# Window attention plus top-6 mixture-of-experts layer with a shared expert

A Trainium2 kernel in raw Bass, and a series of changes to it. Each change is traced through the code, then its result is given.

The kernel normalises 2048 tokens, routes each to six of sixteen experts and starts to scatter the rows from GpSimd into `xs_dram`, ordered by `slot_i`, while the tensor, scalar and vector engines work through the twelve units of the shared expert. A loop over 111 tiles then loads rows through the `xg` ring, runs the expert matmuls with the activations on the scalar engine and the weighting on the vector engine, and stores results from the `y_s` ring. Most of window attention runs on the vector engine between the tiles. GpSimd gathers the stored results by `slot_i` into seven places, and GpSimd (`own_sum`) or the vector engine (`add_results`) adds them into `yacc`. Explicit semaphores order everything: `y_sb` and `put` for results and their stores, `got`, `pool_added` and `added` for gathers and sums, and `rows_ok`, `top_ok` and `done_ok` for the tables read out of the PSUM bank `misc[0]`.

## The inputs

The reference program's inputs, by name, type and shape:

~~~text
L0_attn_x: float32 [2, 1024, 256]
L0_attn_qkv_w: float32 [16, 48]
L0_attn_conv_w0: float32 [8, 1, 3, 3]
L0_attn_conv_b0: float32 [8]
L0_attn_conv_w1: float32 [8, 1, 3, 3]
L0_attn_conv_b1: float32 [8]
L0_attn_proj_w: float32 [16, 16]
L0_attn_proj_b: float32 [16]
L0_attn_ln_w: float32 [16]
L0_attn_ln_b: float32 [16]
L0_ffn_gate_weight: float32 [16, 256]
L0_ffn_e_score_correction_bias: float32 [16]
L0_ffn_gate_proj: float32 [16, 176, 256]
L0_ffn_up_proj: float32 [16, 176, 256]
L0_ffn_down_proj: float32 [16, 256, 176]
L0_ffn_shared_gate_w: float32 [352, 256]
L0_ffn_shared_up_w: float32 [352, 256]
L0_ffn_shared_down_w: float32 [256, 352]
~~~

## The kernel

This version passes the check below. Parts that the changes do not touch are left out, as marked.

~~~python
from contextlib import ExitStack
import concourse.bass as bass
from concourse import mybir
F32 = mybir.dt.float32
F32R = mybir.dt.float32r
I32 = mybir.dt.int32
ALU = mybir.AluOpType
ACT = mybir.ActivationFunctionType
AX = mybir.AxisListType
P = 128
B = 2
ROWS = 1024
H = 256
KT = H // P
T = B * ROWS
C = 16
TOK = H // C
WIN = 8
HD = C // 2
NE = 16
TOP = 6
I = 176
HALF = I // 2
SI = 2 * I
NBLK = 4
BT = T // NBLK
TILES = BT // P
SHARED = -(-SI // P)
UNITS = SHARED * NBLK
UP = 2 * KT * P
WTILE = UP + H
LN_EPS = 1e-5
COMBO = 3 * HD * P
NT = T * TOP // P + NE - 1
RT = NT + 1
KEEP = 8
REC = KT * 2 * I + 2 * H
XW = H + NE
RING = 7
LEAD = 4
LANES = 6
FLIGHT_AHEAD, FLIGHT = 2, 3
PACED = 40
YRING = 4
WINDOW_OPS = (41, 41, 41, 41)
AHEAD = 11
SENT_BY = 32
MARKS = (5, 9, 12, 14, 15, 16)
PARTS = 7
READY = {0: MARKS[0] * TOP, MARKS[0] * TOP - NE + 1: MARKS[1] * TOP, MARKS[1] * TOP - NE + 1: TOK * TOP}
DONE = {first: min(mark * TOP + NE - 1, NT) for first, mark in zip((0,) + MARKS[1:], MARKS[1:])}
C_QKV, C_PROJ, C_GATE = 0, 3 * C, 4 * C
C_ROW = C_GATE + KT * NE
R_BIAS, R_LNW, R_LNB, R_PB, R_CW, R_CB = 0, NE, NE + C, NE + 2 * C, NE + 3 * C, NE + 3 * C + 6 * HD
CONSTS = C_ROW + R_CB + 1
WARM_UP, KEEP_WARM = 22, 10
VISITS = C // 2
SHARED_NORMS = range(4, VISITS)
LTS = 4
ROWS_AT = 6
QKV_JOBS = B * WIN * 2
EARLY_JOBS = QKV_JOBS // 2
FIRST_JOBS = 6
LO_POOL = 2
SILS = 3
ROUTE_PLAN = {-1: 23, 0: 1, 1: 18, 2: 14, 3: 12, 4: 12}
HEADS_PLAN = {7: 1, 8: 2, 9: 2, 10: 1, 11: 1}
TAIL = NE - 2
XCHUNKS = ((0, 4), (4, 10), (10, 16))
OUT_CHUNKS = ((0, 4), (4, 8), (8, 12), (12, 15), (15, 16))
ATTX_AT = {40: ((0, 0),), 41: ((0, 1),), 42: ((0, 2),), 43: ((0, 3),), 44: ((1, 0),), 45: ((1, 1),), 46: ((1, 2),), 47: ((1, 3),),
           65: ((2, 0),), 66: ((2, 1),), 67: ((2, 2),), 68: ((2, 3),), 84: ((3, 0), (3, 1)), 85: ((3, 2), (3, 3))}
TRANSPOSES_AT = {50: (0,), 51: (1,), 52: (2,), 53: (3,), 54: (4,), 55: (5,), 56: (6,), 57: (7,),
                 87: (8, 9), 88: (10, 11), 89: (12, 13), 90: (14, 15)}
XN_AT = 87
XN_OUT_AT = 32
FULL = T * TOP // P
PADS_AT = 2
PROJECTIONS_AT = {91 + j: (j,) for j in range(8)}
PROJECTION_WEIGHTS_AT = range(85, 89)
NORM_AT = 100
GROUPS = ((0, 3), (3, 6), (6, 9), (9, 12), (12, 14), (14, 15), (15, 16))
WIDE = 3
FETCHES = tuple((first, last, k) for first, last in GROUPS for k in range(TOP))
FEW, PLACES = 4, 7
COUNTED = 4
OWN = COUNTED * TOP
TOPS_AT, COUNTS_AT = 8, 10
def place_of(n):
    return n % FEW if n < OWN else n % PLACES
def before_at(n):
    return next((m for m in range(n - 1, -1, -1) if place_of(m) == place_of(n)), None)
def fetched(n):
    return sum(last - first for first, last, _ in (FETCHES[m] for m in range(n + 1) if place_of(m) == place_of(n)))
def quota_until(t):
    return min(sum(WINDOW_OPS) - AHEAD, 7 * min(t, SENT_BY) // 4 + (19 * max(t - SENT_BY, 0) + 9) // 10)
def attention_quota(t):
    return quota_until(t + 1) - quota_until(t)
def late_jobs(s):
    if s not in range(5):
        return (), (), ()
    n = FIRST_JOBS + 2 * s
    return (n,), (), (n + 1,)
def on_vector(n):
    return n >= EARLY_JOBS and n % 4 == 3
def job(n):
    if n < EARLY_JOBS:
        return 0, n // 2, n % 2
    return 1, n % WIN, (n - EARLY_JOBS) // WIN
class Tally:
    def __init__(self):
        self.n = 0
    def add(self, k=1):
        self.n += k
    def value(self):
        return self.n
def build(nc, x, wall, wexp, consts, out):
    ctx = ExitStack()
    with ctx:
        cursor = [16512]
        def at(name, shape, dt=F32, offset=None):
            size = 4
            for n in shape[1:]:
                size *= n
            if offset is None:
                offset = cursor[0]
                cursor[0] += -(-size // 32) * 32
            return nc.alloc_sbuf_tensor_at(name, shape, dt, offset=offset)
        def sem(name):
            return ctx.enter_context(nc.semaphore(name))
        xn_dram = nc.dram_tensor("xn_dram", [T, H], F32).ap()
        xs_dram = nc.dram_tensor("xs_dram", [(NT + 1) * P, XW], F32).ap()
        yacc = at("yacc", [P, TOK * H])
        prod_at = cursor[0]
        prod = at("prod", [P, 2, HD * P])
        upto_c = at("upto_c", [P, NE, TOK], F32R, prod_at + 1792 * 4)
        sc = at("sc", [P, HD * P])
        cst = at("cst", [P, CONSTS])
        ident = at("ident", [P, P])
        mask8 = at("mask8", [P, WIN])
        stats = at("stats", [P, TOK, 6])
        mv = at("mv", [P, TOK, 2])
# ... lines 143 to 210 left out
        guA = [ctx.enter_context(nc.psum_tensor(f"gate{i}", [P, BT], F32)) for i in range(2)]
        guB = [ctx.enter_context(nc.psum_tensor(f"up{i}", [P, BT], F32)) for i in range(2)]
        ps_y = ctx.enter_context(nc.psum_tensor("ps_y", [P, TILES * H], F32))
        misc = [ctx.enter_context(nc.psum_tensor(f"misc{i}", [P, 512], F32)) for i in range(2)]
        x_in = [sem(f"x_in{i}") for i in range(len(XCHUNKS))]
        cst_in, xn_out = sem("cst_in"), sem("xn_out")
        tail_zeros, pads_ok, pad_zeros = sem("tail_zeros"), sem("pads_ok"), sem("pad_zeros")
        xn_in, out_sp, out_act, w_in, tail_in = sem("xn_in"), sem("out_sp"), sem("out_act"), sem("w_in"), sem("tail_in")
        raw_in = [sem(f"raw_in{i}") for i in range(SHARED)]
        sent = [sem(f"sent{i}") for i in range(LANES)]
        xg_in = [sem(f"xg_in{i}") for i in range(RING)]
        put = [sem(f"put{i}") for i in range(YRING)]
        got = [sem(f"got{i}") for i in range(PLACES)]
        added, pool_added = sem("added"), sem("pool_added")
        rows_at = sem("rows_at")
        tops_ok, tops_ps, top_ok, last_ps, done_ok = sem("tops_ok"), sem("tops_ps"), sem("top_ok"), sem("last_ps"), sem("done_ok")
        masks, zeros, gen, stat = sem("masks"), sem("zeros"), sem("gen"), sem("stat")
        rstd_ok, shift_ok, xn_ok, xn_odd = sem("rstd_ok"), sem("shift_ok"), sem("xn_ok"), sem("xn_odd")
        proj_ok, gw_ok, blk_ok, tp, hi_ok, lo_ok = sem("proj_ok"), sem("gw_ok"), sem("blk_ok"), sem("tp"), sem("hi_ok"), sem("lo_ok")
        lt_ps, lt_sb, both_ok, logit_ps, sig_ok = sem("lt_ps"), sem("lt_sb"), sem("both_ok"), sem("logit_ps"), sem("sig_ok")
        qkv_ps, qkv_ok, qkv_odd = sem("qkv_ps"), sem("qkv_ok"), sem("qkv_odd")
        tables, tri_ok, sel_ok, prefix_ps, ediag_ok, erow_ps, rows_ok = (
            sem("tables"), sem("tri_ok"), sem("sel_ok"), sem("prefix_ps"), sem("ediag_ok"), sem("erow_ps"), sem("rows_ok"))
        slots_ok, weights_ok, norm_ok = sem("slots_ok"), sem("weights_ok"), sem("norm_ok")
# ... lines 235 to 249 left out
        Z = qkv[:, 4096:8192]
        xn2 = qkv[:, 8192:12288]
        SC, VAL, PAIR, GS, GR, BEAT, EIGHT, SUM, ONE, TWO = 0, 256, 512, 896, 960, 1024, 1280, 1408, 1536, 1792
        MORE, SAME, COUNT = 512, 768, 1024
        prodf = prod[:, :, :].rearrange("p a b -> p (a b)")
        def area(a, n):
            return prodf[:, a:a + n]
        def ce(a):
            return area(a, 256).rearrange("p (c e) -> p c e", e=NE)
        def lane_runs():
            return [(slice(32 * a + b, 32 * a + 32, 2), b, slice(a, 64, 4)) for a in range(4) for b in range(B)]
        def by_lane(table, b, r):
            return table[ROWS * b:ROWS * (b + 1), :].rearrange("(c r) w -> r c w", c=C)[r]
        places = [gat[:, i, :] for i in range(FEW - 1)] + [spare[:, :], sc[:, 0:WIDE * H]] + [prod[:, i, H:H + WIDE * H] for i in range(2)]
        def bank(n):
            return (misc[1][:, :], ps_y[:, 0:2 * H], ps_y[:, 2 * H:4 * H])[n % 3]
        def normed(engine, n):
            both = sum(m in SHARED_NORMS for m in range(n + 1))
            engine.wait_ge(xn_ok, 2 * (n + 1) - both)
            if n in SHARED_NORMS:
                engine.wait_ge(xn_odd, both)
        def lt_bank(n):
            return (guA[0], guA[1], guB[0], guB[1])[n % LTS][0:2 * NE, 0:2 * P]
        def job_bank(n):
            if FIRST_JOBS <= n < EARLY_JOBS:
                return misc[1][:, :]
            if n < FIRST_JOBS:
                return (misc[1][:, :], ps_y[:, 0:2 * H], ps_y[:, 2 * H:4 * H])[n % 3]
            return (misc[1][:, :], misc[0][:, :], ps_y[:, 0:2 * H], ps_y[:, 2 * H:4 * H])[n % 4]
# ... lines 279 to 284 left out
        def rounds(t, later):
            return t + later + 3
        def landed(engine, lanes, n):
            for i, lane in enumerate(lanes):
                if len(range(i, n, LANES)):
                    engine.wait_ge(lane, 16 * len(range(i, n, LANES)))
        def zero_tiles(engine, t0, t1, done):
            engine.dma_start(xs_dram[t0 * P:t1 * P, :].rearrange("(t p) w -> p t w", p=P),
                             zrow[:, :].unsqueeze(1).to_broadcast([P, t1 - t0, XW])).then_inc(done, 16)
        def zero_pads(engine, queue, quads):
            engine.wait_ge(pads_ok, 1)
            engine.wait_ge(tail_zeros, 16)
            regs = [engine.alloc_register(f"pad_at{quads[0]}_{i}") for i in range(4)]
            for e in quads:
                queue.load(regs, pad_row[0:1, e:e + 4])
                for reg in regs:
                    row0 = queue.snap(reg, min_val=0, max_val=NT * P)
                    engine.dma_start(xs_dram[bass.ds(row0, P), :], zrow[:, :]).then_inc(pad_zeros, 16)
        def zeros_left(engine):
            engine.wait_ge(tail_zeros, 16)
            engine.wait_ge(pad_zeros, 16 * NE)
# ... lines 306 to 311 left out
        def store_out(engine, i, b, done):
            c0, c1 = OUT_CHUNKS[i]
            engine.wait_ge(norm_ok, (c1 - 1) // TILES + 1)
            engine.wait_ge(pool_added, min(OWN, TOP * sum(first < c1 for first, _ in GROUPS)))
            if TOP * sum(first < c1 for first, _ in GROUPS) > OWN:
                engine.wait_ge(added, TOP * sum(first < c1 for first, _ in GROUPS) - OWN)
            for run, b_of, r in lane_runs():
                if b_of == b:
                    engine.dma_start(out[b].rearrange("(c r) w -> r c w", c=C)[r, c0:c1, :],
                                     yacc[run, c0 * H:c1 * H].rearrange("p (c w) -> p c w", w=H)).then_inc(done, 16)
        block = ctx.enter_context(nc.Block())
        @block.sync
        def _(sp):
            for n in range(len(XCHUNKS)):
                load_x(sp, n, 0)
                if n == 1:
                    sp.dma_start(cst[:, :], consts).then_inc(cst_in, 16)
            for m in range(SHARED):
                sp.dma_start(raw[:, m, :], wall[m]).then_inc(raw_in[m], 16)
            sp.wait_ge(zeros, 1)
            zero_tiles(sp, FULL, NT + 1, tail_zeros)
            for e in range(TAIL):
                sp.dma_start(wrec[:, e * REC:(e + 1) * REC], wexp[:, e * REC:(e + 1) * REC]).then_inc(w_in, 16)
            zero_pads(sp, nc.sync, range(0, NE // 2, 4))
            sp.wait_ge(d_ok, UNITS)
            sp.wait_ge(erow_ps, 1)
            sp.wait_ge(rows_ok, 2)
            sp.wait_ge(weights_ok, 1)
            sp.wait_ge(done_ok, 1)
            sp.wait_ge(m_ok, UNITS)
            sp.dma_start(wrec[:, TAIL * REC:], wexp[:, TAIL * REC:]).then_inc(tail_in, 16)
            sp.wait_ge(qkv_ps, QKV_JOBS - WIN)
            def load_tile(t):
                if t in READY:
                    landed(sp, sent, READY[t])
                if t >= RING:
                    sp.wait_ge(mid_ok, t - RING + 1)
                sp.dma_start(xg[:, t % RING, :], xs_dram[t * P:(t + 1) * P, :]).then_inc(xg_in[t % RING], 16)
            def store_tile(t):
                sp.wait_ge(y_sb, t + 1)
                sp.dma_start(xs_dram[t * P:(t + 1) * P, 0:H], y_s[:, t % YRING, :]).then_inc(put[t % YRING], 16)
            for t in range(LEAD):
                load_tile(t)
            for t in range(NT + 3):
                if t + LEAD < NT:
                    load_tile(t + LEAD)
                if t >= 3:
                    store_tile(t - 3)
                if t - XN_OUT_AT in range(2 * 4):
                    run, b, r = lane_runs()[t - XN_OUT_AT]
                    sp.dma_start(by_lane(xn_dram, b, r), xw[run, :, 0:H]).then_inc(xn_out, 16)
                if XN_AT <= t < XN_AT + 2 * 4:
                    sp.wait_ge(attx_ok, 16)
                    sp.wait_ge(xn_out, 16 * 8)
                    run, b, r = lane_runs()[t - XN_AT]
                    sp.dma_start(xn2[run, :], xn_dram[ROWS * b:ROWS * (b + 1), :].rearrange("(k m) w -> k (m w)", m=TOK)[r]
                                 ).then_inc(xn_in, 16)
            for i in range(len(OUT_CHUNKS)):
                store_out(sp, i, 0, out_sp)
            sp.wait_ge(out_sp, 16 * 4 * len(OUT_CHUNKS))
            for i in range(YRING):
                sp.wait_ge(put[i], 16 * len(range(i, NT, YRING)))
        @block.gpsimd
        def _(pool):
            nc.gpsimd.memset(ident[:, :], 0.0).then_inc(gen, 1)
            nc.gpsimd.memset(mask8[:, :], 1.0).then_inc(gen, 1)
            nc.gpsimd.memset(expo[:, :], -0.5).then_inc(gen, 1)
            nc.gpsimd.memset(zrow[:, :], 0.0).then_inc(zeros, 1)
            pool.wait_ge(gen, 3)
            nc.gpsimd.affine_select(out=ident[:, :], in_=ident[:, :], compare_op=ALU.not_equal, fill=1.0, base=0,
                                    pattern=[[-1, P]], channel_multiplier=1).then_inc(masks, 1)
            nc.gpsimd.affine_select(out=mask8[:, :], in_=mask8[:, :], compare_op=ALU.is_ge, fill=0.0, base=0,
                                    pattern=[[-C, WIN]], channel_multiplier=1).then_inc(gen, 1)
            pool.wait_ge(gen, 4)
            nc.gpsimd.affine_select(out=mask8[:, :], in_=mask8[:, :], compare_op=ALU.is_ge, fill=0.0, base=C - 1,
                                    pattern=[[C, WIN]], channel_multiplier=-1).then_inc(masks, 1)
            def power(q):
                c0, c1 = XCHUNKS[q]
                pool.wait_ge(stat, q + 1)
                nc.gpsimd.tensor_tensor(rstd[:, c0:c1], mv[:, c0:c1, 1], expo[:, 0:c1 - c0], ALU.pow).then_inc(rstd_ok, 1)
                pool.wait_ge(rstd_ok, q + 1)
                nc.gpsimd.tensor_tensor(mv[:, c0:c1, 0], mv[:, c0:c1, 0], rstd[:, c0:c1], ALU.mult).then_inc(shift_ok, 1)
            def split_lo(m):
                pool.wait_ge(wsplit_hi, m + 1)
                nc.gpsimd.tensor_tensor(w_lo[:, m, :], raw[:, m, :], w_hi[:, m, :].bitcast(F32), ALU.subtract
                                        ).then_inc(wsplit_lo, 1)
            def split_hi(m):
                pool.wait_ge(raw_in[m], 16)
                nc.gpsimd.tensor_copy(w_hi[:, m, :], raw[:, m, :]).then_inc(wsplit_hi, 1)
            def lo(u):
                pool.wait_ge(ihi_ok, u + 1)
                nc.gpsimd.tensor_tensor(in_lo[:, u % SILS, :], sil[:, u % SILS, :], in_hi[:, u % 2, :].bitcast(F32), ALU.subtract
                                        ).then_inc(ilo_ok, 1)
            nc.gpsimd.memset(prod[:, 1, 0:P], 1.0).then_inc(gen, 1)
            nc.gpsimd.memset(seg[:, :], 1.0).then_inc(gen, 1)
            nc.gpsimd.iota(lane_f[:, :], [[0, 1]], base=0, channel_multiplier=1,
                           allow_small_or_imprecise_dtypes=True).then_inc(tables, 1)
            pool.wait_ge(gen, 6)
            nc.gpsimd.affine_select(out=prod[:, 1, P:2 * P], in_=prod[:, 1, 0:P], compare_op=ALU.is_ge, fill=0.0, base=-1,
                                    pattern=[[1, P]], channel_multiplier=-1).then_inc(tables, 1)
            nc.gpsimd.memset(seg[:, :].rearrange("p (c e) -> p c e", e=NE)[:, :, 0:1], 0.0).then_inc(tables, 1)
            for q in range(len(XCHUNKS)):
                power(q)
# ... lines 415 to 418 left out
            for u in range(LO_POOL):
                lo(u)
            pool.wait_ge(pad_zeros, 16 * NE)
            normed(pool, VISITS - 1)
            pool.wait_ge(weights_ok, 1)
            for n in range(TOK * TOP):
                c, k = divmod(n, TOP)
                if n % (4 * TOP) == 0:
                    pool.wait_ge(slots_ok, c // 4 + 1)
                landed_one = n - (FLIGHT_AHEAD if n < PACED else FLIGHT)
                if landed_one >= 0:
                    pool.wait_ge(sent[landed_one % LANES], 16 * (landed_one // LANES + 1))
                if (n - PACED) * 3 // 5 > 0:
                    pool.wait_ge(mid_ok, (n - PACED) * 3 // 5)
                o = c * KEEP + k
                nc.gpsimd.indirect_dma_start(xs_dram[0:DONE[max(d for d in DONE if d <= c)] * P, :],
                                             bass.IndirectOffsetOnAxis(slot_i[:, o:o + 1], 0), xw[:, c, :], None
                                             ).then_inc(sent[n % LANES], 16)
            def stored(c):
                for i in range(YRING):
                    pool.wait_ge(put[i], 16 * len(range(i, DONE[c], YRING)))
            def own_sum(n):
                first, last, _ = FETCHES[n]
                acc = yacc[:, first * H:last * H]
                pool.wait_ge(got[place_of(n)], 16 * fetched(n))
                if n:
                    pool.wait_ge(pool_added, n)
                nc.gpsimd.tensor_tensor(acc, acc, places[place_of(n)][:, 0:(last - first) * H], ALU.add).then_inc(pool_added, 1)
            landed(pool, sent, TOK * TOP)
            nc.gpsimd.tensor_scalar(slot_i[:, :], slot_i[:, :], float(XW), None, ALU.mult).then_inc(rows_at, 1)
            pool.wait_ge(rows_at, 1)
            pool.wait_ge(y_ok, NBLK)
            pool.wait_ge(done_ok, 1)
            counted = [nc.gpsimd.value_load(done_row[0:1, g:g + 1], min_val=YRING + 1, max_val=NT) for g in range(COUNTED)]
            for n, (first, last, k) in enumerate(FETCHES):
                if k == 0 and n < OWN:
                    pool.wait_ge(y_sb, counted[n // TOP])
                    nc.gpsimd.tensor_tensor(expo[:, 0:1], expo[:, 1:2], expo[:, 2:3], ALU.mult)
                elif k == 0 and first in DONE:
                    stored(first)
                if before_at(n) is not None and before_at(n) < OWN:
                    pool.wait_ge(pool_added, before_at(n) + 1)
                elif before_at(n) is not None:
                    pool.wait_ge(added, before_at(n) + 1 - OWN)
                elif n >= FEW:
                    pool.wait_ge(att_ok, 2 * B)
                for c in range(first, last):
                    o, there = c * KEEP + k, (c - first) * H
                    nc.gpsimd.indirect_dma_start(places[place_of(n)][:, there:there + H], None,
                                                 xs_dram[0:DONE[max(d for d in DONE if d <= first)] * P, :].rearrange("r (w o) -> (r w) o", o=1),
                                                 bass.IndirectOffsetOnAxis(slot_i[:, o:o + 1], 0)).then_inc(got[place_of(n)], 16)
                if 1 <= n < OWN:
                    own_sum(n - 1)
                if n == OWN - 1:
                    own_sum(n)
        @block.scalar
        def _(act):
            def split_hi(m):
                act.wait_ge(raw_in[m], 16)
                nc.scalar.activation(w_hi[:, m, :], raw[:, m, :], ACT.Copy).then_inc(wsplit_hi, 1)
            def norm(n):
                act.wait_ge(shift_ok, [q for q in range(len(XCHUNKS)) if XCHUNKS[q][0] <= 2 * n][-1] + 1)
                for c in (2 * n,) if n in SHARED_NORMS else (2 * n, 2 * n + 1):
                    nc.scalar.activation(xw[:, c, 0:H], yacc[:, c * H:(c + 1) * H], ACT.Identity, bias=mv[:, c, 0:1],
                                         scale=rstd[:, c:c + 1]).then_inc(xn_ok, 1)
            def high(n):
                act.wait_ge(tp, n + 1)
                nc.scalar.activation(xT_hi[:, :, 2 * n * P:(2 * n + 2) * P].rearrange("p k (c l) -> p c k l", c=2),
                                     bank(n).rearrange("p (c k l) -> p c k l", c=2, k=KT), ACT.Copy).then_inc(hi_ok, 1)
            def logits_out(n):
                act.wait_ge(lt_ps, n + 1)
                if n >= LTS:
                    act.wait_ge(logit_ps, n - LTS + 1)
                nc.scalar.activation(lt[:, n % LTS, :], lt_bank(n), ACT.Copy).then_inc(lt_sb, 1)
            def qkv_store(n):
                bt, i, jh = job(n)
# ... lines 495 to 499 left out
            def exponentials(b):
                act.wait_ge(sub_ok, b + 1)
                nc.scalar.activation(sc[:, :], sc[:, :], ACT.Exp, scale=HD ** -0.5).then_inc(exp_ok, 1)
            def silu(u):
                act.wait_ge(g_ps, u + 1)
                if u >= SILS:
                    act.wait_ge(d_ok, u - SILS + 1)
                nc.scalar.activation(sil[:, u % SILS, :], guA[u % 2][:, :], ACT.Silu).then_inc(sil_ok, 1)
            def hi(u):
                if u >= 2:
                    act.wait_ge(d_ok, u - 1)
                act.wait_ge(m_ok, u + 1)
                nc.scalar.activation(in_hi[:, u % 2, :], sil[:, u % SILS, :], ACT.Copy).then_inc(ihi_ok, 1)
            load_x(act, 0, 1)
            act.wait_ge(zeros, 1)
# ... lines 515 to 531 left out
            act.wait_ge(logit_ps, VISITS)
            nc.scalar.activation(area(SC, 256), misc[0][:, 0:TOK * NE], ACT.Sigmoid).then_inc(sig_ok, 1)
            for u in range(UNITS):
                first, second, last = late_jobs(u - 2)
# ... lines 536 to 546 left out
            zeros_left(act)
            act.wait_ge(rows_ok, 2)
            for n in range(EARLY_JOBS, QKV_JOBS):
                if not on_vector(n):
                    qkv_store(n)
            def columns(t):
                if t - 3 in EXP_AT:
                    act.wait_ge(xt_sb, t)
                act.wait_ge(second_ps, rounds(t, -2))
                nc.scalar.activation(xgT[:, t % 2, :], guB[t % 2][:, 0:H], ACT.Copy).then_inc(xt_sb, 1)
            def gate(t):
                act.wait_ge(first_ps, t + 1)
                if t >= 2:
                    act.wait_ge(mid_ok, t - 1)
                nc.scalar.activation(gate_s[:, t % 2, :], guA[t % 2][:, 0:I], ACT.Silu).then_inc(gate_ok, 1)
            def middle(t):
                if t in EXP_AT:
                    act.wait_ge(it_sb, t)
                act.wait_ge(first_ps, t + 3)
                nc.scalar.activation(interT[:, t % 2, :], ps_y[0:HALF, t % 2 * 2 * H + H:(t % 2 + 1) * 2 * H], ACT.Copy).then_inc(it_sb, 1)
            def result(t):
                if t + 2 in EXP_AT and t:
                    act.wait_ge(y_sb, t)
                act.wait_ge(second_ps, rounds(t, 3))
                if t >= YRING:
                    act.wait_ge(put[t % YRING], 16 * (t // YRING))
                elif t == 0:
                    act.wait_ge(qkv_ps, QKV_JOBS)
                nc.scalar.activation(y_s[:, t % YRING, :], ps_y[:, t % 2 * 2 * H:t % 2 * 2 * H + H], ACT.Copy).then_inc(y_sb, 1)
            def late_step(t):
                for b, piece in ATTX_AT.get(t, ()):
                    bt, br = divmod(b, 2)
                    if (b, piece) == (0, 0):
                        act.wait_ge(xn_out, 16 * 8)
                        landed(act, sent, TOK * TOP)
                    act.wait_ge(att_ok, b + 1)
                    src = qkv[:, b * COMBO:b * COMBO + HD * P]
                    dst = xrow[:, bt * 2048:(bt + 1) * 2048].rearrange("p (i j r d) -> p r d i j", i=WIN, j=16, r=2)[:, br]
                    if br == 0:
                        src = src.rearrange("p (d i j) -> p d i j", d=HD, i=WIN)
                    else:
                        src = src.rearrange("p (d j i) -> p d i j", d=HD, i=WIN)
                    some = slice(2 * piece, 2 * piece + 2)
                    nc.scalar.activation(dst[:, some], src[:, some], ACT.Copy).then_inc(attx_ok, 1)
                for j in TRANSPOSES_AT.get(t, ()):
                    bt, i = divmod(j, WIN)
                    act.wait_ge(at_ps, j + 1)
                    for l in range(2):
                        src = misc[j % 2][:, 0:2 * P].rearrange("p (h c a l) -> p l h c a", h=2, a=4, l=2)[:, l]
                        dst = qkv[:, 0:4096].rearrange("p (v a h l e c b) -> p v e b l h c a", v=4, a=4, h=2, l=2, e=2, b=B
                                                       )[:, i % 4, i // 4, bt, l]
                        last_copy = nc.scalar.activation(dst, src, ACT.Identity, bias=row[:, R_CB:R_CB + 1])
                    last_copy.then_inc(at_sb, 1)
                if t == NORM_AT:
                    act.wait_ge(var_ok, 1)
                    nc.scalar.activation(prod[:, 0, 0:2 * P], mx[:, :, :].rearrange("p h t -> p (h t)"), ACT.Sqrt).then_inc(dev_ok, 1)
                for j in PROJECTIONS_AT.get(t, ()):
                    act.wait_ge(z_ps, j + 1)
                    nc.scalar.activation(xrow[:, j * 512:(j + 1) * 512], misc[j % 2][:, :], ACT.Square).then_inc(sq_ok, 1)
            act.wait_ge(qkv_ps, QKV_JOBS - WIN)
            act.wait_ge(d_ok, UNITS)
# ... lines 608 to 613 left out
                    middle(t - 2)
                if t in EXP_AT:
                    exponentials(EXP_AT[t])
                else:
                    if t >= 3:
                        result(t - 3)
                    if t + 2 < NT:
                        columns(t + 2)
                late_step(t)
            for i in range(len(OUT_CHUNKS)):
                store_out(act, i, 1, out_act)
            act.wait_ge(out_act, 16 * 4 * len(OUT_CHUNKS))
        @block.tensor
        def _(pe):
            pe.wait_ge(masks, 1)
            for _ in range(WARM_UP):
                nc.tensor.matmul(guA[0][:, 0:P], ident[:, :], ident[:, :], start=True, stop=True)
            def transposes(n):
                if n >= 3:
# ... lines 633 to 658 left out
            def qkv_job(n):
# ... lines 660 to 669 left out
                if n == EARLY_JOBS + 1:
                    pe.wait_ge(rows_ok, 2)
                    pe.wait_ge(done_ok, 1)
                if n == EARLY_JOBS + 2:
                    pe.wait_ge(y_ok, NBLK)
                if before >= 0:
                    if on_vector(before):
                        pe.wait_ge(qkv_odd, (before - EARLY_JOBS) // 4 + 1)
                    else:
                        pe.wait_ge(qkv_ok, before + 1 - max(before + 1 - EARLY_JOBS, 0) // 4)
                for q, (xs, ws) in enumerate(((xT_hi, blk_hi), (xT_lo, blk_hi), (xT_hi, blk_lo))):
                    last = nc.tensor.matmul(job_bank(n)[:, 0:3 * C * WIN], xs[:, jh, 2 * i + bt:T:16], ws[:, :], start=(q == 0), stop=(q == 2))
# ... lines 682 to 691 left out
                    last = nc.tensor.matmul(misc[0][:, wide + n * NE:wide + (n + 1) * NE], all1[:, :], upto_c[:, :, mark - 1],
                                            start=True, stop=True, skip_group_check=True)
                last.then_inc(prefix_ps, 1)
            def expert_rows():
                pe.wait_ge(ediag_ok, 1)
                nc.tensor.matmul(misc[0][:, 384:512], all1[:, :], ediag[:, :], start=True, stop=True,
                                 skip_group_check=True).then_inc(erow_ps, 1)
            def column_tops():
                pe.wait_ge(tops_ok, 1)
                pe.wait_ge(rows_ok, 2)
                nc.tensor.transpose(misc[0][0:TOK, 0:P], tops[:, :], ident[:, :]).then_inc(tops_ps, 1)
            def tops_in_row():
                pe.wait_ge(top_ok, 1)
                nc.tensor.matmul(misc[0][0:1, P:P + TOK], top[:, :], ident[0:TOK, 0:TOK], start=True, stop=True,
                                 skip_group_check=True).then_inc(last_ps, 1)
            def gate_up(u, between):
                tile, b = u % SHARED, u // SHARED
                if u >= 2:
                    pe.wait_ge(m_ok, u - 1)
# ... lines 711 to 772 left out
            def columns(t):
                pe.wait_ge(xg_in[t % RING], 16 * (t // RING + 1))
                if t >= 2:
                    pe.wait_ge(xt_sb, t - 1)
                for k in range(KT):
                    last = nc.tensor.transpose(guB[t % 2][:, k * P:(k + 1) * P], xg[:, t % RING, k * P:(k + 1) * P], ident[:, :])
                return last
# ... lines 780 to 857 left out
        def _(dve):
            mine = Tally()
            def do(ins):
                ins.then_inc(step, 1)
                mine.add()
            def settle(but=0):
                dve.wait_ge(step, mine.value() - but)
            def tt(o, a, b, op, but=0):
                settle(but)
                do(nc.vector.tensor_tensor(o, a, b, op))
# ... lines 868 to 885 left out
            def norm(n):
                dve.wait_ge(shift_ok, [q for q in range(len(XCHUNKS)) if XCHUNKS[q][0] <= 2 * n][-1] + 1)
                c = 2 * n + 1
                nc.vector.tensor_scalar(xw[:, c, 0:H], yacc[:, c * H:(c + 1) * H], rstd[:, c:c + 1], mv[:, c, 0:1], ALU.mult, ALU.add
                                        ).then_inc(xn_odd, 1)
            def sum_of_both():
                dve.wait_ge(masks, 1)
                nc.vector.tensor_tensor(both[:, :], ident[0:2 * NE, 0:NE], ident[0:2 * NE, NE:2 * NE], ALU.add).then_inc(both_ok, 1)
# ... lines 894 to 934 left out
            def dispatch_constants():
                dve.wait_ge(tables, 3)
                do(nc.vector.tensor_copy(all1[:, :], prod[:, 1, 0:P]))
                do(nc.vector.tensor_copy(begins[:, 0, 0:NE], zrow[:, 0:NE]))
                nc.vector.tensor_copy(tri[:, :], prod[:, 1, P:2 * P]).then_inc(tri_ok, 1)
# ... lines 940 to 954 left out
            def eights(values):
                settle()
                for c in range(TOK):
                    do(nc.vector.max(area(EIGHT + c * KEEP, KEEP), values[:, c, :]))
                    if c % 4 == 3:
                        yield
            def routing():
# ... lines 962 to 1061 left out
                yield
                def every(ap, n):
                    return ap[:, n * NE:(n + 1) * NE].unsqueeze(1).to_broadcast([P, TOK, NE])
                dve.wait_ge(weights_ok, 1)
# ... lines 1066 to 1113 left out
                settle()
                nc.vector.tensor_scalar(ediag[:, :], ident[:, :], one, None, ALU.mult).then_inc(ediag_ok, 1)
                yield
            def tile_experts():
                dve.wait_ge(weights_ok, 1)
                dve.wait_ge(erow_ps, 1)
                nc.vector.tensor_scalar(w_row[:, :], misc[0][0:1, 384:384 + RT], float(REC), None, ALU.mult).then_inc(rows_ok, 1)
                nc.vector.tensor_scalar(e_row[:, :], misc[0][0:1, 384:384 + RT], float(H), None, ALU.add).then_inc(rows_ok, 1)
            def column_max():
                dve.wait_ge(tops_ps, 1)
                nc.vector.tensor_reduce(top[:, :], misc[0][0:TOK, 0:P], AX.X, ALU.max).then_inc(top_ok, 1)
            def tiles_done():
                dve.wait_ge(last_ps, 1)
                groups = last_f[0:1, 0:COUNTED]
                do(nc.vector.tensor_reduce(groups, misc[0][0:1, P:P + COUNTED * WIDE].rearrange("p (g c) -> p g c", c=WIDE), AX.X, ALU.max))
                settle()
                do(nc.vector.tensor_scalar(last_i[:, :], groups, P - 1.0, None, ALU.add))
                settle()
                do(nc.vector.tensor_scalar(last_i[:, :], last_i[:, :], 7, None, ALU.logical_shift_right))
                settle()
                nc.vector.tensor_scalar(done_row[:, :], last_i[:, :], float(YRING), None, ALU.add).then_inc(done_ok, 1)
            def mult(u):
                dve.wait_ge(u_ps, u + 1)
                dve.wait_ge(sil_ok, u + 1)
                nc.vector.tensor_tensor(sil[:, u % SILS, :], guB[u % 2][:, :], sil[:, u % SILS, :], ALU.mult).then_inc(m_ok, 1)
            def lo(u):
                dve.wait_ge(ihi_ok, u + 1)
                nc.vector.tensor_tensor(in_lo[:, u % SILS, :], sil[:, u % SILS, :], in_hi[:, u % 2, :].bitcast(F32), ALU.subtract
                                        ).then_inc(ilo_dve, 1)
# ... lines 1143 to 1165 left out
            def qkv_store(n):
# ... lines 1167 to 1171 left out
                last.then_inc(qkv_odd, 1)
            def keys(ap, d):
                return ap.rearrange("p (d w k) -> p d k w", d=HD, k=WIN)[:, d]
            def attention():
# ... lines 1176 to 1184 left out
                    def score(d, but):
                        to = s if d == 0 else prod[:, d % 2, :]
                        qd = q.rearrange("p (d w q) -> p d w q", d=HD, q=WIN)[:, d]
                        tt(to.rearrange(kwq, k=WIN, q=WIN), qd.unsqueeze(1).to_broadcast([P, WIN, 16, WIN]),
                           keys(k, d).unsqueeze(3).to_broadcast([P, WIN, 16, WIN]), ALU.mult, but)
# ... lines 1190 to 1251 left out
            def middle(t, weight):
                dve.wait_ge(gate_ok, t + 1)
                nc.vector.scalar_tensor_tensor(inter_s[:, t % 2, :], guA[t % 2][:, I:2 * I], xg[:, t % RING, bass.ds(weight, 1)],
                                               gate_s[:, t % 2, :], ALU.mult, ALU.mult).then_inc(mid_ok, 1)
            def tile_columns(t):
                dve.wait_ge(xt_sb, t)
                dve.wait_ge(second_ps, rounds(t, -2))
                nc.vector.tensor_copy(xgT[:, t % 2, :], guB[t % 2][:, 0:H]).then_inc(xt_sb, 1)
            def tile_middle(t):
                if t:
                    dve.wait_ge(it_sb, t)
                dve.wait_ge(first_ps, t + 3)
                nc.vector.tensor_copy(interT[:, t % 2, :], ps_y[0:HALF, t % 2 * 2 * H + H:(t % 2 + 1) * 2 * H]).then_inc(it_sb, 1)
            def tile_result(t):
                if t:
                    dve.wait_ge(y_sb, t)
                dve.wait_ge(second_ps, rounds(t, 3))
                if t >= YRING:
                    dve.wait_ge(put[t % YRING], 16 * (t // YRING))
                nc.vector.tensor_copy(y_s[:, t % YRING, :], ps_y[:, t % 2 * 2 * H:t % 2 * 2 * H + H]).then_inc(y_sb, 1)
            Zt = Z.rearrange("p (t c) -> p t c", c=C)
            var = mx[:, :, :].rearrange("p h t -> p (h t)")
            dev, newton = prod[:, 0, 0:2 * P], prod[:, 1, 0:2 * P]
            def projected(j):
                dve.wait_ge(sq_ok, j + 1)
                nc.vector.tensor_tensor(Zt[:, 32 * j:32 * j + 32, :], misc[j % 2][:, :].rearrange("p (t c) -> p t c", c=C),
                                        row[:, R_LNW:R_LNW + C].unsqueeze(1).to_broadcast([P, 32, C]), ALU.mult).then_inc(z_sb, 1)
                do(nc.vector.tensor_reduce(var[:, 32 * j:32 * j + 32],
                                           xrow[:, j * 512:(j + 1) * 512].rearrange("p (t c) -> p t c", c=C), AX.X, ALU.add))
            def normalise():
# ... lines 1282 to 1297 left out
                for b in range(NBLK):
# ... lines 1299 to 1305 left out
                    settle()
                    dve.wait_ge(pool_added, min(OWN, TOP * sum(first < (b + 1) * TILES for first, _ in GROUPS)))
                    dve.wait_ge(added, sums.value())
                    nc.vector.tensor_tensor(acc, acc, part.rearrange("p t c -> p c t"), ALU.add).then_inc(norm_ok, 1)
                    parts.add()
                    yield
            sums, parts = Tally(), Tally()
            def add_results(n):
                first, last, _ = FETCHES[n]
                acc = yacc[:, first * H:last * H]
                dve.wait_ge(got[place_of(n)], 16 * fetched(n))
                if sums.value():
                    dve.wait_ge(added, sums.value())
                if parts.value():
                    dve.wait_ge(norm_ok, parts.value())
                nc.vector.tensor_tensor(acc, acc, places[place_of(n)][:, 0:(last - first) * H], ALU.add).then_inc(added, 1)
                sums.add()
            route = routing()
            heads = attention()
            for u in range(-1, UNITS):
# ... lines 1326 to 1329 left out
                if u > LO_POOL:
                    lo(u - 1)
                if u == UNITS - 1:
                    lo(u)
                if u >= SHARED + 1 and (u - 1) % SHARED == 0:
                    y_sum(u // SHARED - 1)
                if u == ROWS_AT + 2:
                    assert next(route, None) is None
                    tile_experts()
                if u == TOPS_AT + 2:
                    column_max()
                for _ in range(HEADS_PLAN.get(u, 0)):
                    next(heads)
            y_sum(NBLK - 1)
            tiles_done()
            zeros_left(dve)
            for i in range(EARLY_JOBS // 4):
                qkv_store(EARLY_JOBS + 4 * i + 3)
                next(heads)
# ... lines 1349 to 1352 left out
            sets = [[dve.alloc_register(f"weight_of{s}_{i}") for i in range(4)] for s in range(2)]
            dve.wait_ge(rows_ok, 2)
            for t in range(NT):
                if t % 4 == 0:
# ... lines 1357 to 1363 left out
                    if t >= 3:
                        tile_result(t - 3)
                    tile_columns(t + 2)
                for _ in range(attention_quota(t)):
                    next(heads)
                if t in PROJECTION_WEIGHTS_AT:
                    next(weights, None)
                for j in PROJECTIONS_AT.get(t - 1, ()):
                    projected(j)
                if t >= NORM_AT:
                    next(late)
            assert next(heads, None) is None
            for i, _ in enumerate(late):
                if i % 2:
                    add_results(OWN + sums.value())
            for n in range(OWN + sums.value(), len(FETCHES)):
                add_results(n)
EXP_AT = {next(t for t in range(1, NT) if quota_until(t - 1) >= sum(WINDOW_OPS[:b]) + 17 - AHEAD): b for b in range(2 * B)}
def kernel(**inputs):
# ... lines 1383 to 1386 left out
    def tiles_up(w):
        w = np.concatenate([w, np.zeros((-len(w) % P, H), w.dtype)])
        return w.reshape(-1, P, KT, P).transpose(0, 3, 2, 1)
    def tiles_down(w):
        w = np.concatenate([w, np.zeros((-len(w) % P, H), w.dtype)])
        return w.reshape(-1, P, H)
# ... lines 1393 to 1404 left out
    bias = np.tile(np.concatenate([a["L0_attn_conv_b0"], a["L0_attn_conv_b1"]]), WIN)[:, None]
    gate = a["L0_ffn_gate_weight"].T.reshape(KT, P, NE).transpose(1, 0, 2).reshape(P, KT * NE)
    consts = np.ascontiguousarray(np.concatenate(
        [np.tile(a["L0_attn_qkv_w"], (WIN, 1)), np.tile(a["L0_attn_proj_w"], (WIN, 1)), gate,
# ... lines 1409 to 1411 left out
    args = [nc.dram_tensor(k, v.shape, mybir.dt.from_np(v.dtype), kind="ExternalInput").ap() for k, v in arrays.items()]
    o = nc.dram_tensor("out", (B, ROWS, H), F32, kind="ExternalOutput").ap()
# ... lines 1414 to 1417 left out
~~~

## The check

Each version is built for the chip and then run in the instruction-level simulator with its race detector on. The run must end, and the outputs must be finite and agree with the reference within bounds. A version can fail by a data race (a PSUM bank conflict among them), a semaphore race, a deadlock, NaN or inf, wrong values, a read of memory that it has not written, or a refusal by the build. The simulator fills memory that was never written with NaN and refuses most reads of bytes that still belong to an earlier tile.

## Change 1, to the kernel above

~~~diff
--- before.py
+++ after.py
@@ -222,7 +222,6 @@
         put = [sem(f"put{i}") for i in range(YRING)]
         got = [sem(f"got{i}") for i in range(PLACES)]
         added, pool_added = sem("added"), sem("pool_added")
-        rows_at = sem("rows_at")
         tops_ok, tops_ps, top_ok, last_ps, done_ok = sem("tops_ok"), sem("tops_ps"), sem("top_ok"), sem("last_ps"), sem("done_ok")
         masks, zeros, gen, stat = sem("masks"), sem("zeros"), sem("gen"), sem("stat")
         rstd_ok, shift_ok, xn_ok, xn_odd = sem("rstd_ok"), sem("shift_ok"), sem("xn_ok"), sem("xn_odd")
@@ -444,9 +443,6 @@
                 if n:
                     pool.wait_ge(pool_added, n)
                 nc.gpsimd.tensor_tensor(acc, acc, places[place_of(n)][:, 0:(last - first) * H], ALU.add).then_inc(pool_added, 1)
-            landed(pool, sent, TOK * TOP)
-            nc.gpsimd.tensor_scalar(slot_i[:, :], slot_i[:, :], float(XW), None, ALU.mult).then_inc(rows_at, 1)
-            pool.wait_ge(rows_at, 1)
             pool.wait_ge(y_ok, NBLK)
             pool.wait_ge(done_ok, 1)
             counted = [nc.gpsimd.value_load(done_row[0:1, g:g + 1], min_val=YRING + 1, max_val=NT) for g in range(COUNTED)]
~~~

The change removes the `rows_at` semaphore, the multiplication of `slot_i` by XW, and the wait for all scatters that stood before it. Two things are to be checked: whether every gather from `xs_dram` still follows the scatters and stores it depends on, and whether the values in `slot_i` are in the unit by which the gather's rearranged view of `xs_dram` is indexed.

The scatter loop waits for landed scatters only through `landed_one`, which is n - 3 from n = 40 on, so scatters 93 to 95 now have no wait on GpSimd. `load_tile(39)` still waits for all 96 through `READY`, and tiles before it need only 30 or 54. A counted group waits for `y_sb` at a tile count plus `YRING`, and `result` for tile t waits for the store of tile t - 4. Later groups wait in `stored`. The stores a group needs have therefore landed before its gathers.

The scatter indexes axis 0 of `xs_dram` itself with `slot_i`, so slot s means row s. The gather reads through `.rearrange("r (w o) -> (r w) o", o=1)`, whose axis 0 counts single floats, and there row s starts at 272 s because `XW` is 272. The removed multiplication by `float(XW)` made that conversion.

Without it slot s fetches 256 floats starting at element s, which lies in row s // 272. Slots stay below 14208, so every gather reads rows 0 to 53. These belong to tile 0 and hold finite results, nearly always of other tokens, mixed with weight columns, and the sums put them into `yacc`: the output is wrong.

Verdict: it gives wrong values.

Result: the version gave wrong values.

~~~text
output 0 (2, 1024, 256): relative error 7.257e-01 (under 2e-2 is asked for); farthest at (1, 633, 147): 9.175227165222168 for -1.4094548225402832
~~~

## Change 2, to the kernel above

~~~diff
--- before.py
+++ after.py
@@ -130,6 +130,7 @@
             return ctx.enter_context(nc.semaphore(name))
         xn_dram = nc.dram_tensor("xn_dram", [T, H], F32).ap()
         xs_dram = nc.dram_tensor("xs_dram", [(NT + 1) * P, XW], F32).ap()
+        y_dram = nc.dram_tensor("y_dram", [NT * P, H], F32).ap()
         yacc = at("yacc", [P, TOK * H])
         prod_at = cursor[0]
         prod = at("prod", [P, 2, HD * P])
@@ -222,7 +223,6 @@
         put = [sem(f"put{i}") for i in range(YRING)]
         got = [sem(f"got{i}") for i in range(PLACES)]
         added, pool_added = sem("added"), sem("pool_added")
-        rows_at = sem("rows_at")
         tops_ok, tops_ps, top_ok, last_ps, done_ok = sem("tops_ok"), sem("tops_ps"), sem("top_ok"), sem("last_ps"), sem("done_ok")
         masks, zeros, gen, stat = sem("masks"), sem("zeros"), sem("gen"), sem("stat")
         rstd_ok, shift_ok, xn_ok, xn_odd = sem("rstd_ok"), sem("shift_ok"), sem("xn_ok"), sem("xn_odd")
@@ -444,9 +444,6 @@
                 if n:
                     pool.wait_ge(pool_added, n)
                 nc.gpsimd.tensor_tensor(acc, acc, places[place_of(n)][:, 0:(last - first) * H], ALU.add).then_inc(pool_added, 1)
-            landed(pool, sent, TOK * TOP)
-            nc.gpsimd.tensor_scalar(slot_i[:, :], slot_i[:, :], float(XW), None, ALU.mult).then_inc(rows_at, 1)
-            pool.wait_ge(rows_at, 1)
             pool.wait_ge(y_ok, NBLK)
             pool.wait_ge(done_ok, 1)
             counted = [nc.gpsimd.value_load(done_row[0:1, g:g + 1], min_val=YRING + 1, max_val=NT) for g in range(COUNTED)]
@@ -465,12 +462,10 @@
                 for c in range(first, last):
                     o, there = c * KEEP + k, (c - first) * H
                     nc.gpsimd.indirect_dma_start(places[place_of(n)][:, there:there + H], None,
-                                                 xs_dram[0:DONE[max(d for d in DONE if d <= first)] * P, :].rearrange("r (w o) -> (r w) o", o=1),
+                                                 y_dram[0:DONE[max(d for d in DONE if d <= first)] * P, :],
                                                  bass.IndirectOffsetOnAxis(slot_i[:, o:o + 1], 0)).then_inc(got[place_of(n)], 16)
-                if 1 <= n < OWN:
+                if 1 <= n <= OWN:
                     own_sum(n - 1)
-                if n == OWN - 1:
-                    own_sum(n)
         @block.scalar
         def _(act):
             def split_hi(m):
~~~

The change adds `y_dram`, points the result gathers at its rows, drops the `slot_i` scaling with the scatter wait before it, and issues the last `own_sum` one gather later. Two things are to be checked: whether each `pool_added` count the gather loop waits for comes from `own_sum` calls issued before that wait, and whether every row gathered from `y_dram` has been written by then.

`own_sum(n - 1)` now runs for n from 1 to `OWN` = 24, each time behind the waits and gathers of iteration n. Iteration 24 uses place 24 % 7 = 3, and `before_at(24)` is 23 because 23 % 4 = 3, so it waits for `pool_added` at 24. In front of that wait stand `own_sum(0)` to `own_sum(22)`, which give 23. `own_sum(23)` stands behind it on the same queue, so GpSimd would wait for itself there.

The diff creates `y_dram` and names it in one other line, the gather's source. `store_tile` still writes `xs_dram[t * P:(t + 1) * P, 0:H]`. The gate of group 0, `y_sb` at `counted[0]`, counts results whose stores go to `xs_dram`, so it says nothing about `y_dram`.

The unscaled `slot_i` does fit the rows of `y_dram`, but those rows hold nothing. The first gather of iteration 0 moves 128 rows of 256 floats of never-written memory, which the simulator filled with NaN. This happens 24 iterations before the blocked wait, so the NaN is met first.

Verdict: it produces NaN or inf.

Result: the version produced NaN or inf.

~~~text
NonfiniteError: y_dram has 32768 nan elements, 100% of the runs that the gather moves
~~~

## Change 3, to the kernel above

~~~diff
--- before.py
+++ after.py
@@ -83,8 +83,9 @@
 WIDE = 3
 FETCHES = tuple((first, last, k) for first, last in GROUPS for k in range(TOP))
 FEW, PLACES = 4, 7
-COUNTED = 4
-OWN = COUNTED * TOP
+COUNTED = 7
+OWN = 2 * TOP
+ADD_AT = {93 + _n - OWN: (_n,) for _n in range(OWN, 4 * TOP)}
 TOPS_AT, COUNTS_AT = 8, 10
 def place_of(n):
     return n % FEW if n < OWN else n % PLACES
@@ -434,9 +435,6 @@
                 nc.gpsimd.indirect_dma_start(xs_dram[0:DONE[max(d for d in DONE if d <= c)] * P, :],
                                              bass.IndirectOffsetOnAxis(slot_i[:, o:o + 1], 0), xw[:, c, :], None
                                              ).then_inc(sent[n % LANES], 16)
-            def stored(c):
-                for i in range(YRING):
-                    pool.wait_ge(put[i], 16 * len(range(i, DONE[c], YRING)))
             def own_sum(n):
                 first, last, _ = FETCHES[n]
                 acc = yacc[:, first * H:last * H]
@@ -449,13 +447,12 @@
             pool.wait_ge(rows_at, 1)
             pool.wait_ge(y_ok, NBLK)
             pool.wait_ge(done_ok, 1)
-            counted = [nc.gpsimd.value_load(done_row[0:1, g:g + 1], min_val=YRING + 1, max_val=NT) for g in range(COUNTED)]
+            counted = [nc.gpsimd.value_load(done_row[0:1, g:g + 1], min_val=YRING + 1, max_val=NT + YRING) for g in range(COUNTED)]
             for n, (first, last, k) in enumerate(FETCHES):
-                if k == 0 and n < OWN:
+                if k == 0:
                     pool.wait_ge(y_sb, counted[n // TOP])
-                    nc.gpsimd.tensor_tensor(expo[:, 0:1], expo[:, 1:2], expo[:, 2:3], ALU.mult)
-                elif k == 0 and first in DONE:
-                    stored(first)
+                    g = n // TOP
+                    nc.gpsimd.tensor_tensor(expo[:, g:g + 1], ident[:, 0:1], ident[:, 1:2], ALU.mult)
                 if before_at(n) is not None and before_at(n) < OWN:
                     pool.wait_ge(pool_added, before_at(n) + 1)
                 elif before_at(n) is not None:
@@ -620,6 +617,9 @@
                     if t + 2 < NT:
                         columns(t + 2)
                 late_step(t)
+            for t in range(NT, NT + YRING):
+                act.wait_ge(put[t % YRING], 16 * (t // YRING))
+                nc.scalar.activation(mask8[:, t - NT:t - NT + 1], lane_f[:, :], ACT.Copy).then_inc(y_sb, 1)
             for i in range(len(OUT_CHUNKS)):
                 store_out(act, i, 1, out_act)
             act.wait_ge(out_act, 16 * 4 * len(OUT_CHUNKS))
@@ -1125,7 +1125,12 @@
             def tiles_done():
                 dve.wait_ge(last_ps, 1)
                 groups = last_f[0:1, 0:COUNTED]
-                do(nc.vector.tensor_reduce(groups, misc[0][0:1, P:P + COUNTED * WIDE].rearrange("p (g c) -> p g c", c=WIDE), AX.X, ALU.max))
+                wide = sum(last - first == WIDE for first, last in GROUPS)
+                do(nc.vector.tensor_reduce(groups[:, 0:wide], misc[0][0:1, P:P + wide * WIDE].rearrange("p (g c) -> p g c", c=WIDE), AX.X,
+                                           ALU.max))
+                for g in range(wide, COUNTED):
+                    first, last = GROUPS[g]
+                    do(nc.vector.tensor_reduce(groups[:, g:g + 1], misc[0][0:1, P + first:P + last], AX.X, ALU.max))
                 settle()
                 do(nc.vector.tensor_scalar(last_i[:, :], groups, P - 1.0, None, ALU.add))
                 settle()
@@ -1370,6 +1375,8 @@
                     next(weights, None)
                 for j in PROJECTIONS_AT.get(t - 1, ()):
                     projected(j)
+                for n in ADD_AT.get(t, ()):
+                    add_results(n)
                 if t >= NORM_AT:
                     next(late)
             assert next(heads, None) is None
~~~

The change gates all seven gather groups on runtime counts of `y_sb`, adds YRING closing increments on the scalar engine, and moves twelve sums from GpSimd into the vector tile loop. Two things are to be checked: whether each `add_results` at `ADD_AT` waits only for gathers that tiles already past the vector engine can release, and whether `y_sb` reaching `counted[g]` implies every store group g reads has landed.

`add_results(12)` to `add_results(23)` run in vector iterations 93 to 104. Iteration 93 first calls `projected(1)`, which waits for `sq_ok` at 2 from `late_step(92)`. On the in-order scalar queue that stands behind `result(89)` and behind `late_step(84)`, which waited for `att_ok` at 4. So `y_sb` reaches 90, while group 2 reads at most `DONE[0]` = 69 tiles and asks for at most 73. Iteration 99 calls `projected(7)`, behind `result(95)`: 96, against 87 + 4 = 91 for group 3. Gathers 14 to 17 need `pool_added` up to 12, issued by n = 11. Gathers 19 to 23 need `added` 1 to 5, raised in iterations 93 to 97. No sum waits for later vector work.

For d tiles `counted[g]` is d + 4. Increment d + 4 belongs to tile d + 3, which first waits on `put[t % YRING]` for the store of tile d - 1; earlier increments cover earlier tiles. The closing loop gives increments 112 to 115, waiting for 27 stores on lane 3 and 28 on lanes 0, 1 and 2: all 111.

Verdict: it passes the check.

Result: the version passed the check.
